# A change to a kernel

A Trainium2 kernel in raw Bass for eight cores. Each change is traced through the code before it is run; then its result is given, and at the end why.

## The inputs

The reference program's inputs, by name, type and shape, before any split over the cores:

~~~text
x: float32 [128, 64, 512]
cond_2048: float32 [128, 512]
L0_cond_coupling: float32 [512, 512]
L0_cond_bias: float32 [512]
L1_cond_W_emb: float32 [512, 1024]
L1_cond_b_emb: float32 [1024]
L1_cond_g_norm: float32 [512]
L1_cond_W_qkv: float32 [512, 1536]
L1_cond_g_q: float32 [32]
L1_cond_g_k: float32 [32]
L1_cond_W_out: float32 [512, 512]
~~~

## The kernel

This version passes the check below. Parts that the changes do not touch are left out, as marked.

~~~python
from contextlib import ExitStack
import numpy as np
import concourse.bass as bass
from concourse import mybir
F32 = mybir.dt.float32
F32R = mybir.dt.float32r
F16 = mybir.dt.float16
I32 = mybir.dt.int32
ALU = mybir.AluOpType
ACT = mybir.ActivationFunctionType
AX = mybir.AxisListType
CORES = 8
P = 128
DT, EPSILON, ALPHA, BETA, CLAMP = 0.01, 0.08, 0.7, 0.8, 20.0
HEADS, EPS = 16, 1e-6
STAGES = 4
P_SHIFT = ALPHA / BETA
def rk4_weights():
    q1, q2, q3, q4, p, drive = np.eye(6)
    half = 0.5 * DT
# ... lines 21 to 26 left out
    base = [
# ... lines 28 to 32 left out
    step = [half, half, DT, DT / 6.0]
    return step, base, p_next
def fhn_attention_program():
    B, T, N = 16, 64, 512
    C = N // P
    CB = C * B
    HALF = CB // 2
    D = N // HEADS
    HG = P // D
    G = HEADS // HG
# ... lines 43 to 46 left out
    INST = T * STAGES
# ... lines 48 to 52 left out
    STEP, BASE, PNEXT = rk4_weights()
    Q1, Q2, Q3, Q4, PP, DR = range(6)
    STEP_IN = [STEP[3], STEP[0], STEP[1], STEP[2]]
    GAIN = [[float(BASE[s][i] * STEP_IN[i] / STEP[s]) for i in range(4)] for s in range(4)]
    PGAIN = [float(BASE[s][PP] / STEP[s]) for s in range(4)]
    QTOP = [float(PNEXT[i] * STEP_IN[i]) for i in range(4)]
    PTOP = float(PNEXT[PP])
# ... lines 60 to 67 stand in the diff
    x_T = dram_in("x_T", (P, T, C, B))
    cond_T = dram_in("cond_T", (P, C, B))
    coup_T = dram_in("coup_T", (P, C, N))
# ... lines 71 to 78 left out
    out = nc.dram_tensor("out", (B, T, N), F32, kind="ExternalOutput").ap()
    x1_scratch = nc.dram_tensor("x1_scratch", (B, T, N), F32, kind="Internal").ap()
    v_scratch = nc.dram_tensor("v_scratch", (B, 2, T, N), F32, kind="Internal").ap()
    with ExitStack() as ctx:
        def sb(name, shape, dt=F32):
            return ctx.enter_context(nc.sbuf_tensor(name, shape, dt))
# ... lines 85 to 110 stand in the diff
        ps_shift, ps_gain = (psum[:, 5 + n, 0:CB].rearrange("p (c b) -> p c b", b=B) for n in range(2))
        ps_O, ps_oT, ps_Y = [psum[:, 0, :], psum[:, 6, :]], psum[:, 1, :], psum[:, 7, :]
# ... lines 113 to 118 stand in the diff
        coup_hi = sb("coup_hi", [P, C, N], F16)
        coup_lo = sb("coup_lo", [P, C, N], F16)
        coup_max = sb("coup_max", [P, C + 1])
# ... lines 122 to 137 left out
        scale = sb("scale", [P, 1])
        unscale = sb("unscale", [P, 1])
        q_scale = sb("q_scale", [P, STAGES])
        sq_scale = sb("sq_scale", [P, STAGES])
        q_limit = sb("q_limit", [P, 2])
        p_limit = sb("p_limit", [P, 2])
        x_all = sb("x_all", [P, T, CB])
        cond_sb = sb("cond_sb", [P, C, B])
# ... lines 146 to 153 stand in the diff
        q_sq = sb("q_sq", [P, CB])
        x_scaled = sb("x_scaled", [P, CB])
        drive = sb("drive", [P, CB])
        sq_limit = sb("sq_limit", [P, 1])
        p_part = sb("p_part", [P, STAGES, CB])
# ... lines 159 to 164 stand in the diff
        x1_sq = sb("x1_sq", [P, C, P])
        x1_sq_sum = sb("x1_sq_sum", [P, P])
# ... lines 167 to 206 left out
        ident_zero, ident_ready, ones_ready, half_ready, zeros_ready = (
            sem(n) for n in ("ident_zero", "ident_ready", "ones_ready", "half_ready", "zeros_ready"))
        max_ready1, maxT_ready, row_max_ready, max_spread, scale_step, scale_ready, scalars_ready = (
            sem(n) for n in ("max_ready1", "maxT_ready", "row_max_ready", "max_spread", "scale_step", "scale_ready",
                             "scalars_ready"))
        coup_hi_ready, coup_lo_ready, bias_ready = sem("coup_hi_ready"), sem("coup_lo_ready"), sem("bias_ready")
        emb_done, emb_step, emb_ready = sem("emb_done"), sem("emb_step"), sem("emb_ready")
# ... lines 214 to 224 stand in the diff
        x1_ready, x1_sq_ready, x1_sq_summed, sumsq_ready, mean_ready, rms_col_ready = (
            sem(n) for n in ("x1_ready", "x1_sq_ready", "x1_sq_summed", "sumsq_ready", "mean_ready", "rms_col_ready"))
        xg_ready, xg_hi_ready, xg_lo_ready = sem("xg_ready"), sem("xg_hi_ready"), sem("xg_lo_ready")
        x1_turned, x1_row_ready, qkv_done, shift_rows_ready = (
            sem(n) for n in ("x1_turned", "x1_row_ready", "qkv_done", "shift_rows_ready"))
# ... lines 230 to 234 left out
        qk_turned, QT_ready, KT_ready = sem("qk_turned"), sem("QT_ready"), sem("KT_ready")
        v_loaded, x1_loaded, y_stored = (
            [sem(f"{n}{k}") for k in range(2)] for n in ("v_loaded", "x1_loaded", "y_stored"))
        KT_diag_act, KT_diag_dve, S_ready, max_ready, shifted_ready, probs_ready = (
            sem(n) for n in ("KT_diag_act", "KT_diag_dve", "S_ready", "max_ready", "shifted_ready", "probs_ready"))
        sum_ready, rcp_ready, PT_ready, PT_copied, O_ready, o_ready, oT_ready = (
            sem(n) for n in ("sum_ready", "rcp_ready", "PT_ready", "PT_copied", "O_ready", "o_ready", "oT_ready"))
        oT_hi_ready, oT_lo_ready, Y_ready, Y_copied, resid_ready, y_ready = (
# ... lines 243 to 252 stand in the diff
        def halves_before(d):
            return sum(PRODUCT_HALVES[slot % 4] for slot in range(d))
        def at(slot):
            return [(tile, slot - SLOTS * (tile + 1)) for tile in range(LAST) if 0 <= slot - SLOTS * (tile + 1) < LASTS]
# ... lines 257 to 260 left out
        def to_steps(a):
            return a.unsqueeze(2).to_broadcast([P, B, TT])
        def one_in_two(a, e):
# ... lines 264 to 278 stand in the diff
        PART_PIECES = C * N // PIECE
        WQKV_AT, WOUT_AT = 5, 66
# ... lines 281 to 338 left out
        def _(pe):
            def background(slot):
                if EMB_AT <= slot < EMB_AT + 2 * C * C // EMB_PER_SLOT:
                    if slot == EMB_AT:
                        pe.wait_ge(wemb_in, 16)
                    for j in range(EMB_PER_SLOT):
                        chunk, k = divmod((slot - EMB_AT) * EMB_PER_SLOT + j, C)
                        to = (ps_shift, ps_gain)[chunk // C][:, chunk % C, :]
                        chunk = (chunk + C) % (2 * C)
                        mm = pe.matmul(to, wemb_f32[:, k, chunk * P:(chunk + 1) * P], cond_sb[:, k, :],
                                       start=(k == 0), stop=(k == C - 1))
                        if k == C - 1:
                            mm.then_inc(emb_done, 1)
                for tile, i in [(-1, slot - SHIFT_AT + QKV_AT)] + at(slot):
                    if tile >= 0 and i in SUMSQ_AT:
                        sum_squares(tile, [c for c in range(C) if SUMSQ_AT[c] == i])
                    if tile >= 0 and i == TURN_AT:
# ... lines 356 to 362 stand in the diff
                if tile:
                    pe.wait_ge(x1_row_ready, 2 * tile)
                for c in chunks:
                    pe.wait_ge(x1_sq_ready, C * tile + c + 1)
                    mm = pe.matmul(ps_sumsq, x1_sq[:, c, :], ones[:, 0:1], start=(c == 0), stop=(c == C - 1))
                    if c == C - 1:
                        mm.then_inc(sumsq_ready, 1)
            def turn(tile):
                pe.wait_ge(mean_ready, tile + 1)
                for c in range(C):
                    mm = pe.transpose(ps_tile[:, c * P:(c + 1) * P], x1_flat(tile)[:, c, :], ident[:, :])
                    if c == C - 1:
                        mm.then_inc(x1_turned, 1)
            def turn_qk(tile, part, groups, bank):
                for g in groups:
                    if g == 0:
# ... lines 379 to 384 stand in the diff
            def project(run, lo, hi):
                tile = run - 1
                for j in range(lo // 2, (hi + 1) // 2):
                    part, r = divmod(j, PRODUCTS)
# ... lines 389 to 392 left out
                    first = part == (1 if tile == LAST else 0)
# ... lines 394 to 397 left out
                    if r == 0:
                        if run == 0:
                            pe.wait_ge((emb_ready, emb_step, emb_step)[part], 1)
                            pe.wait_ge(wqkv_hi_ready, PART_PIECES * (part + 1))
                        elif run == 1:
# ... lines 403 to 410 stand in the diff
                        pe.wait_ge(wqkv_lo_ready, PART_PIECES * (part + 1))
                    mm = pe.matmul(ps_qkv[part][:, n0:n1], a[:, c, :], w[:, c, part * N + n0:part * N + n1],
                                   start=(r == 0), stop=(r == PRODUCTS - 1))
# ... lines 414 to 463 stand in the diff
            pe.wait_ge(row_max_ready, 1)
            pe.wait_ge(ones_ready, 1)
            pe.matmul(psum[:, 7, 0:1], ones[0:1, :], max_row[0:1, P:P + 1], start=True, stop=True).then_inc(max_spread, 1)
            for n in range(INST):
                couple(n)
                background(n)
# ... lines 470 to 483 left out
            def scores(i):
# ... lines 485 to 487 left out
                for g in range(G):
                    if i and g % (G // 2) == 0:
                        pe.wait_ge(shifted_ready, 2 * i - 1 + g // (G // 2))
                    for b in range(2):
                        mm = pe.matmul(ps_S[b * T:(b + 1) * T, g * HG * T:(g + 1) * HG * T],
# ... lines 493 to 496 left out
            def transpose_probs(i):
                pe.wait_ge(probs_ready, 2 * i + 2)
                for hp in range(HP):
                    mm = pe.transpose(ps_PT[:, hp * P:(hp + 1) * P],
                                      probs[:, 2 * hp:2 * hp + 2, :].rearrange("p h k -> p (h k)"), ident[:, :])
                mm.then_inc(PT_ready, 1)
            def attend(i):
# ... lines 504 to 507 left out
                for hp in range(HP):
                    for b in range(2):
                        mm = pe.matmul(ps_O[i % 2][b * T:(b + 1) * T, hp * 2 * D:(hp + 1) * 2 * D],
# ... lines 511 to 513 left out
            def transpose_o(i):
# ... lines 515 to 517 left out
                for c in range(C):
                    mm = pe.transpose(ps_oT[:, c * P:(c + 1) * P], o_row[:, c * P:(c + 1) * P], ident[:, :])
# ... lines 520 to 552 left out
        def _(act):
            to_q = [act.alloc_register(f"to_q{s}") for s in range(STAGES)]
            to_sq = [act.alloc_register(f"to_sq{s}") for s in range(STAGES)]
            def background(slot):
# ... lines 557 to 571 left out
                if slot in SHIFT_COPY_AT:
                    j = SHIFT_COPY_AT.index(slot)
                    part, half = divmod(j, 2)
# ... lines 575 to 577 left out
                for tile, i in at(slot):
# ... lines 579 to 585 left out
                    if i in ROW_AT:
                        copy_x1_row(tile, ROW_AT.index(i))
# ... lines 588 to 596 stand in the diff
                        act.wait_ge(rms_col_ready, tile + 1)
                        if tile:
                            act.wait_ge(qk_turned, 2 * tile)
                        act.activation(qk_row[:, j * PIECE:(j + 1) * PIECE], ps_qkv[part][:, half * PIECE:(half + 1) * PIECE],
                                       ACT.Copy, scale=rms_col[:, 0:1]).then_inc(qk_scaled, 1)
                    if i in V_COPY_AT:
# ... lines 603 to 615 left out
            def keep_qk(tile, part, bank, halves=range(2)):
                steps = slice(tile * TT, (tile + 1) * TT)
                act.wait_ge(qk_turned, 2 * tile + (part if tile < LAST else 1 - part) + 1)
                if tile == 0:
                    act.wait_ge(gqk_ready, 1)
                    act.wait_ge(wqkv_lo_ready, len(QKV_PIECES))
                for k in halves:
                    turned = bank[:, k * PIECE:(k + 1) * PIECE].rearrange("p (g b t) -> p g b t", g=G // 2, t=TT)
                    for g in range(G // 2):
                        if part == 0:
                            o = act.activation(QT_parts[k][:, g, :, steps], turned[:, g, :, :], ACT.Copy, scale=gqk_col[:, 0:1])
                        else:
                            o = act.activation(KT[:, k * G // 2 + g, :, steps], turned[:, g, :, :], ACT.Copy)
                    o.then_inc((QT_ready, KT_ready)[part], 1)
            def split_xg(tile, c):
# ... lines 631 to 633 left out
                act.activation(xg_hi[(tile + 1) % 2][:, c, :], xg[:, c, :], ACT.Copy).then_inc(xg_hi_ready, 1)
            def copy_x1_row(tile, half):
                cols = slice(half * PIECE, (half + 1) * PIECE)
                act.wait_ge(x1_turned, tile + 1)
# ... lines 638 to 647 stand in the diff
                act.wait_ge(q1_ready, t + 1)
                for s in range(2, STAGES):
                    act.activation(q1_part[:, s, :], q1[:, :], ACT.Copy, scale=GAIN[s][0]).then_inc(q1_part_ready, 1)
# ... lines 651 to 675 stand in the diff
                if t == 0:
                    act.reg_load(to_q[s], q_scale[0:1, s:s + 1].bitcast(I32))
                    act.reg_load(to_sq[s], sq_scale[0:1, s:s + 1].bitcast(I32))
# ... lines 679 to 690 stand in the diff
                    act.wait_ge(KT_ready, 2 * TILES)
                if i >= 2:
                    act.wait_ge(S_ready, 2 * i - 2)
                for h in range(HG // 2):
                    r = slice(h * D, (h + 1) * D)
                    o = act.activation(KT_diag[i % 2][r, :, :, h, :], KT[r, :, 2 * i:2 * i + 2, :], ACT.Copy)
# ... lines 697 to 752 left out
        def _(dve):
# ... lines 754 to 765 left out
            def background(slot):
                if slot in GS_AT:
                    scale_and_shift(GS_AT.index(slot))
                if slot in GAINS_AT:
                    head_gains(GAINS_AT.index(slot))
                for tile, i in at(slot):
                    if i == MEAN_AT:
                        mean_square(tile)
                    for j in (j for j in range(4) if HEAD_SUM_AT[j] == i):
                        sum_heads(tile, j)
# ... lines 776 to 829 left out
            def scale_and_shift(step):
# ... lines 831 to 837 left out
                else:
                    dve.wait_ge(emb_step, 1)
                    stt(gs[:, :, :], gs[:, :, :], 1.0, cols(g_norm_col[:, :]), ALU.add, ALU.mult).then_inc(emb_ready, 1)
            def head_gains(step):
                if step == 0:
                    dve.wait_ge(gcols_in, 16 * 2 * HG)
                    dve.tensor_tensor(gqk_col[:, :], gq_col[:, :], gk_col[:, :], ALU.mult).then_inc(gqk_step, 1)
                else:
# ... lines 846 to 857 stand in the diff
                                  ALU.min, ALU.max).then_inc(q1_ready, 1)
            def add_x1(t):
                tile, k = divmod(t, TT)
                dve.wait_ge(q1_ready, t + 2)
# ... lines 862 to 867 left out
            def add_to(dst, src, weight, other):
                return stt(dst, src, weight, other, ALU.mult, ALU.add)
            def add_to_p(t, s):
                if s == 0:
                    dve.wait_ge(p_sum_first, t + 1)
                else:
# ... lines 874 to 944 stand in the diff
                    dve.tensor_reduce(coup_max[:, c:c + 1], coup_f32[:, c, :], AX.X, ALU.max, apply_absolute_value=True).then_inc(max_ready1, 1)
                dve.wait_ge(max_ready1, C)
                dve.tensor_reduce(coup_max[:, C:C + 1], coup_max[:, 0:C], AX.X, ALU.max).then_inc(max_ready1, 1)
                dve.wait_ge(maxT_ready, 1)
                dve.tensor_reduce(max_row[0:1, P:P + 1], psum[0:1, 6, 0:P], AX.X, ALU.max).then_inc(row_max_ready, 1)
# ... lines 950 to 960 left out
                dve.tensor_scalar(bits(scale), bits(exponent), -1.0, float((127 + 14 + 127) * one), ALU.mult, ALU.add).then_inc(scale_ready, 1)
                then(dve.tensor_scalar(bits(unscale), bits(exponent), float(-14 * one), None, ALU.add))
                dve.wait_ge(scale_ready, 1)
# ... lines 964 to 971 stand in the diff
                    dve.wait_ge(coup_hi_ready, c + 1)
# ... lines 973 to 980 stand in the diff
            add_x1(T - 1)
            last_tile()
            S = ps_S.rearrange("p (h k) -> p h k", k=T)
            halves = [slice(half * HP, (half + 1) * HP) for half in range(2)]
            def row_max(i, half):
                h = halves[half]
                dve.wait_ge(S_ready, 2 * i + half + 1)
                dve.tensor_reduce(neg_max[:, h], S[:, h, :], AX.X, ALU.max, negate=True).then_inc(max_ready, 1)
# ... lines 989 to 1008 left out
            def split_oT(i):
                dve.wait_ge(oT_hi_ready, i + 1)
                flat = "p c n -> p (c n)"
# ... lines 1012 to 1044 left out
        def _(pool):
            def make_drive(t):
                x_wait(pool, t)
                pool.tensor_scalar(x_scaled[:, :], x_all[:, t, :], scale[:, 0:1], None, ALU.mult).then_inc(x_scaled_ready, 1)
                pool.wait_ge(x_scaled_ready, t + 1)
                pool.tensor_tensor(drive[:, :].rearrange("p (c b) -> p c b", b=B), x_scaled[:, :].rearrange("p (c b) -> p c b", b=B),
# ... lines 1051 to 1058 stand in the diff
                                   drive[:, :].unsqueeze(1).to_broadcast([P, STAGES - 1, CB]), ALU.add).then_inc(pd_ready, 1)
                pool.wait_ge(pd_ready, 2 * t + 2)
                pool.wait_ge(q1_part_ready, 2 * t + 2)
                pool.tensor_tensor(base[:, 2:STAGES, :], q1_part[:, 2:STAGES, :], pd_part[:, 2:STAGES, :], ALU.add).then_inc(base23_ready, 1)
            def head_roots(done, first, heads, pieces):
# ... lines 1064 to 1070 left out
            def norm_heads(tile, j):
                row = qk_row[:, j * PIECE:(j + 1) * PIECE].rearrange("p (h d) -> p h d", d=D)
# ... lines 1073 to 1083 left out
            def background(slot):
# ... lines 1085 to 1102 left out
                for tile, i in at(slot):
# ... lines 1104 to 1127 left out
                    for e in (e for e in range(2) if V_ADD_AT[e] == i):
                        row = one_in_two(v_row[:, e, :], e)
                        pool.wait_ge(v_scaled, 2 * tile + e + 1)
                        pool.wait_ge(shift_rows_ready, 6)
                        pool.tensor_tensor(row, row, one_in_two(shift_rows[:, 2 * N:3 * N], e), ALU.add).then_inc(v_row_ready, 1)
            def find_limit(k, side):
                pool.tensor_scalar(q_limit[:, k:k + 1], scale[:, :], side * CLAMP / STEP_IN[0], None, ALU.mult)
                pool.tensor_scalar(p_limit[:, k:k + 1], scale[:, :], side * CLAMP - P_SHIFT, None, ALU.mult).then_inc(scalars_ready, 1)
# ... lines 1136 to 1142 stand in the diff
                pool.wait_ge(bias_ready, 1)
                make_drive(0)
                pool.wait_ge(scalars_ready, 2)
                pool.tensor_tensor(sq_limit[:, :], q_limit[:, 0:1], q_limit[:, 0:1], ALU.mult).then_inc(scalars_ready, 1)
                add_drive0(0)
                for k in range(2):
                    pool.wait_ge(scalars_ready, 3 + k)
                    pool.tensor_tensor(sq_limit[:, :], sq_limit[:, :], sq_scale[:, 0:1], ALU.mult).then_inc(scalars_ready, 1)
                find_limit(1, -1.0)
            pool.memset(ident[:, :], 0.0).then_inc(ident_zero, 1)
# ... lines 1153 to 1158 stand in the diff
            start()
            for n in range(INST):
# ... lines 1161 to 1166 stand in the diff
                if s == 3 and t + 1 < T:
                    add_drive0(t + 1)
            for slot in range(INST, INST + LASTS):
                background(slot)
            root(LAST)
# ... lines 1172 to 1191 left out
def kernel(x, cond_2048, L0_cond_coupling, L0_cond_bias, L1_cond_W_emb, L1_cond_b_emb, L1_cond_g_norm,
# ... lines 1193 to 1206 left out
    for core in range(CORES):
        own = slice(core * b, (core + 1) * b)
# ... lines 1209 to 1215 left out
~~~

## The check

Each version is built for the chip and then run in the instruction-level simulator with its race detector on. The run must end, and the outputs must be finite and agree with the reference within bounds. A version can fail by a data race, a semaphore race, a deadlock, NaN or inf, wrong values, a read of memory that it has not written, or a refusal by the build. The simulator fills memory that was never written with NaN and refuses most reads of bytes that still belong to an earlier tile.

## Change 1, to the kernel above

~~~diff
--- before.py
+++ after.py
@@ -60,8 +60,7 @@
     assert all(abs(BASE[s][DR] / STEP[s] - 1.0) < 1e-12 for s in range(4)) and abs(PNEXT[DR]) < 1e-15
     for s in range(4):
         GAIN[s][s] += STEP_IN[s]
-    GAIN = [[-g for g in row] for row in GAIN]
-    QTOP = [-w for w in QTOP]
+    assert PGAIN[0] == -1.0
     nc = bass.Bass("TRN2", target_bir_lowering=False)
     def dram_in(name, shape):
         return nc.dram_tensor(name, shape, F32, kind="ExternalInput").ap()
@@ -85,26 +84,11 @@
         def sem(name):
             return ctx.enter_context(nc.semaphore(name))
         psum = ctx.enter_context(nc.psum_tensor("psum", [P, 8, 512], F32))
-        BANK, APART = 512, 256
-        BASE_FROM, SUMS_FROM = BANK, [0, 3 * BANK - APART - CB]
-        assert 2 * CB <= APART <= BANK // 2 and SUMS_FROM[1] >= 2 * BANK
-        ps_flat = psum[:, :, :].rearrange("p a n -> p (a n)")
-        def four_columns(turn, h):
-            base_from = BASE_FROM + turn * CB + h * HALF
-            first, step = min(base_from, SUMS_FROM[h]), abs(base_from - SUMS_FROM[h])
-            a = ps_flat[:, first:first + 2 * step].rearrange("p (u r) -> p u r", u=2)[:, :, 0:2 * APART]
-            return a.rearrange("p u (v x) -> p x u v", v=2)[:, 0:HALF, :, :]
-        ps_sum4 = [[four_columns(turn, h) for h in range(2)] for turn in range(2)]
-        ps_base = [ps_flat[:, BASE_FROM + turn * CB:BASE_FROM + (turn + 1) * CB] for turn in range(2)]
-        ps_own = [ps_flat[:, BASE_FROM + APART + turn * CB:BASE_FROM + APART + (turn + 1) * CB] for turn in range(2)]
-        def ps_both(chunk):
-            first = SUMS_FROM[chunk // 2]
-            a = ps_flat[:, first:first + 2 * APART].rearrange("p (k x) -> p k x", k=2)
-            return a[:, :, (chunk % 2) * B:(chunk % 2 + 1) * B]
-        def ps_hi(chunk):
-            return ps_both(chunk)[:, 0, :]
-        def ps_rest(chunk):
-            return ps_both(chunk)[:, 1, :]
+        ps_couple = [psum[:, 2 * h, 0:HALF] for h in range(2)]
+        ps_issued = psum[:, 1, 0:CB]
+        ps_turn = psum[:, 3, :]
+        def ps_chunk(chunk):
+            return psum[:, 2 * (chunk // 2), (chunk % 2) * B:(chunk % 2 + 1) * B]
         ps_tile = psum[:, 4, :]
         ps_sumsq = psum[:, 4, 0:1]
         ps_qkv = [psum[:, 5 + n, :] for n in range(3)]
@@ -113,6 +97,7 @@
         ps_S = psum[:, 2:4, :].rearrange("p a n -> p (a n)")
         ps_PT = psum[:, 4:6, :].rearrange("p a n -> p (a n)")
         ident = sb("ident", [P, P])
+        ident_16 = sb("ident_16", [P, P], F16)
         ones = sb("ones", [P, P])
         minus_half = sb("minus_half", [P, 1])
         coup_f32 = sb("coup_f32", [P, C, N])
@@ -146,8 +131,10 @@
         q_first = sb("q_first", [P, CB])
         q1 = sb("q1", [P, CB])
         stage_out = [sb(f"stage_out{s}", [P, CB]) for s in range(STAGES)]
-        tanh_hl = [sb(f"tanh_hl{k}", [P, C, 2 * B], F16) for k in range(2)]
+        tanh_step = [sb(f"tanh_step{k}", [P, CB]) for k in range(2)]
         tanh_f32 = [sb(f"tanh_f32{k}", [P, CB]) for k in range(2)]
+        tanh_first = sb("tanh_first", [P, C, B], F16)
+        tanh_moved = sb("tanh_moved", [P, C, B], F16)
         tanh_delta = sb("tanh_delta", [P, C, B], F16)
         p_state = sb("p_state", [P, CB])
         p_sum = sb("p_sum", [P, CB])
@@ -159,6 +146,8 @@
         pd_part = sb("pd_part", [P, STAGES, CB])
         q1_part = sb("q1_part", [P, STAGES, CB])
         base = sb("base", [P, STAGES, CB])
+        own = sb("own", [P, CB])
+        known = [sb(f"known{k}", [P, CB]) for k in range(2)]
         gs = sb("gs", [P, C, B])
         shift = sb("shift", [P, C, B])
         x1_tile = [sb(f"x1_tile{k}", [P, C, B, TT]) for k in range(2)]
@@ -214,11 +203,14 @@
         wqkv_hi_ready, wqkv_lo_ready = sem("wqkv_hi_ready"), sem("wqkv_lo_ready")
         wout_hi_ready, wout_lo_ready = sem("wout_hi_ready"), sem("wout_lo_ready")
         gqk_ready, gqk_step = sem("gqk_ready"), sem("gqk_step")
-        input_ready, tanh_hi_ready, tanh_f32_ready, tanh_lo_ready, coupled = (
-            sem(n) for n in ("input_ready", "tanh_hi_ready", "tanh_f32_ready", "tanh_lo_ready", "coupled"))
-        sq_ready, own_put, base_put = sem("sq_ready"), sem("own_put"), sem("base_put")
-        q1_ready, p_ready, p_part0_ready, p_part_ready, p_sum_first, p_sum_step = (
-            sem(n) for n in ("q1_ready", "p_ready", "p_part0_ready", "p_part_ready", "p_sum_first", "p_sum_step"))
+        input_ready, tanh_f32_ready, tanh_first_ready, delta_ready, coupled = (
+            sem(n) for n in ("input_ready", "tanh_f32_ready", "tanh_first_ready", "delta_ready", "coupled"))
+        issued_summed, moved_ready, moved_used, ident_16_ready = (
+            sem(n) for n in ("issued_summed", "moved_ready", "moved_used", "ident_16_ready"))
+        sq_ready, own_ready, base_ready, known_ready = (
+            sem(n) for n in ("sq_ready", "own_ready", "base_ready", "known_ready"))
+        q1_ready, p_ready, p_part_ready, p_sum_first, p_sum_step = (
+            sem(n) for n in ("q1_ready", "p_ready", "p_part_ready", "p_sum_first", "p_sum_step"))
         x_scaled_ready, drive_ready, pd_ready, q1_part_ready = (
             sem(n) for n in ("x_scaled_ready", "drive_ready", "pd_ready", "q1_part_ready"))
         base23_ready, base3_step = sem("base23_ready"), sem("base3_step")
@@ -243,10 +235,8 @@
             sem(n) for n in ("oT_hi_ready", "oT_lo_ready", "Y_ready", "Y_copied", "resid_ready", "y_ready"))
         def x_wait(eng, t):
             eng.wait_ge(x_in[t * XCH // T], 16)
-        def anew(n):
-            return n == 0 or n % 2 == 1
-        def anew_before(n):
-            return 0 if n == 0 else 1 + n // 2
+        def tanh_of(n):
+            return tanh_f32[n % 2] if n % STAGES else tanh_step[n // STAGES % 2]
         def stage_in(n):
             return q_first if n == 0 else stage_out[(n - 1) % STAGES]
         LAST = TILES - 1
@@ -264,15 +254,15 @@
             return a.rearrange("p (h e d) -> p h e d", e=2, d=D)[:, :, e, :]
         SQ_AT, SUMSQ_AT, MEAN_AT, RMS_AT, TURN_AT, ROW_AT = [2, 2, 3, 3], [4, 5, 5, 5], 6, 7, 7, [9, 10]
         XG_AT, HI_AT, LO_AT = [2, 3, 4, 4], [3, 5, 5, 6], [5, 6, 7, 7]
-        QKV_AT, PRODUCT_HALVES = 8, [3, 5, 3, 5]
+        QKV_AT, PRODUCT_HALVES, MOVED_STAGE = 8, [4, 4, 2, 4], 3
         PRODUCTS = 3 * C
-        QK_COPY_AT, V_COPY_AT = [14, 14, 21, 21], [26, 27]
-        QK_ADD_AT, V_ADD_AT = [15, 15, 22, 24], [29, 29]
-        HEAD_SQ_AT, HEAD_SUM_AT, HEAD_ROOT_AT, HEAD_NORM_AT = [17, 17, 25, 25], [18, 22, 26, 30], [19, 23, 27, 31], [20, 25, 28, 33]
-        QT_AT, KT_AT, QT_COPY_AT, KT_COPY_AT = [27, 27, 27, 28], [34, 35, 35, 35], 29, 37
+        QK_COPY_AT, V_COPY_AT = [15, 16, 22, 23], [29, 30]
+        QK_ADD_AT, V_ADD_AT = [16, 17, 23, 24], [31, 32]
+        HEAD_SQ_AT, HEAD_SUM_AT, HEAD_ROOT_AT, HEAD_NORM_AT = [18, 19, 25, 26], [20, 24, 28, 32], [21, 25, 29, 33], [22, 27, 30, 35]
+        QT_AT, KT_AT, QT_COPY_AT, KT_COPY_AT = [29, 29, 31, 31], [37, 37, 39, 39], 32, 40
         LASTS = KT_COPY_AT + 1
-        EMB_AT, EMB_PER_SLOT, GS_AT, SHIFT_HI_AT, SHIFT_LO_AT, SHIFT_AT = 1, 2, [12, 17, 18], [14, 15, 16, 17], [15, 17, 19, 21], 18
-        SHIFT_COPY_AT = [25, 26, 31, 32, 44, 45]
+        EMB_AT, EMB_PER_SLOT, GS_AT, SHIFT_HI_AT, SHIFT_LO_AT, SHIFT_AT = 1, 2, [12, 17, 18], [14, 15, 16, 17], [15, 17, 19, 21], 20
+        SHIFT_COPY_AT = [27, 28, 34, 35, 44, 45]
         PIECE = 256
         QKV_PIECES = [(c, j) for j in range(3 * N // PIECE) for c in range(C)]
         OUT_PIECES = [(c, j) for j in range(N // PIECE) for c in range(C)]
@@ -356,7 +346,7 @@
                         turn(tile)
                     for part, slots in ((0, QT_AT), (1, KT_AT)):
                         if tile >= 0 and i in slots:
-                            turn_qk(tile, part, [g for g in range(G) if slots[g] == i], ps_qkv[0])
+                            turn_qk(tile, part, [g for g in range(G) if slots[g] == i], ps_turn)
                     if QKV_AT <= i and halves_before(i - QKV_AT) < 2 * 3 * PRODUCTS:
                         project(tile + 1, halves_before(i - QKV_AT), min(halves_before(i - QKV_AT + 1), 2 * 3 * PRODUCTS))
             def sum_squares(tile, chunks):
@@ -379,6 +369,8 @@
                         pe.wait_ge(qk_normed, 4 * tile + 2 * (part if tile < LAST else 1 - part) + 2)
                         if part and tile < LAST:
                             pe.wait_ge(QT_ready, 2 * tile + 2)
+                        if part == 0 and 0 < tile < LAST:
+                            pe.wait_ge(KT_ready, 2 * tile)
                     mm = pe.transpose(bank[:, g * P:(g + 1) * P], qk_row[:, part * N + g * P:part * N + (g + 1) * P], ident[:, :])
                     if g == G - 1:
                         mm.then_inc(qk_turned, 1)
@@ -403,8 +395,6 @@
                             pe.wait_ge(shift_rows_ready, 2 * (part + 1))
                         elif part < 2:
                             pe.wait_ge(qk_scaled, len(QK_COPY_AT) * (tile - 1) + 2 * (part + 1))
-                            if part == 0:
-                                pe.wait_ge(KT_ready, 2 * tile)
                         else:
                             pe.wait_ge(v_scaled, 2 * tile)
                     if run == 0 and r == C:
@@ -414,50 +404,35 @@
                     if r == PRODUCTS - 1 and n1 == N:
                         mm.then_inc(qkv_done, 1)
             def couple(n):
-                hl = tanh_hl[anew_before(n) % 2]
                 first, second = range(2), range(2, C)
-                def lo_products(ks, chunks):
-                    for k in ks:
-                        if n == 0:
-                            pe.wait_ge(coup_lo_ready, k + 1)
-                        for chunk in chunks:
-                            pe.matmul(ps_hi(chunk), coup_lo[:, k, chunk * P:(chunk + 1) * P], hl[:, k, 0:B],
-                                      start=(k == 0 and chunk == chunks[0]), stop=False, skip_group_check=True)
-                def hi_products(ks, chunks):
+                def products(w, x, ks, chunks, anew=False):
                     for k in ks:
                         for chunk in chunks:
-                            mm = pe.matmul(ps_both(chunk), coup_hi[:, k, chunk * P:(chunk + 1) * P],
-                                           hl[:, k, :].rearrange("p (h b) -> p h b", h=2), start=False,
-                                           stop=(k == C - 1 and chunk == chunks[-1]), skip_group_check=True)
+                            mm = pe.matmul(ps_chunk(chunk), w[:, k, chunk * P:(chunk + 1) * P], x[:, k, :],
+                                           start=(anew and k == 0 and chunk % 2 == 0), stop=(k == C - 1), skip_group_check=True)
                     return mm
-                def delta_products(ks, chunks):
-                    for k in ks:
-                        for chunk in chunks:
-                            mm = pe.matmul(ps_rest(chunk), coup_hi[:, k, chunk * P:(chunk + 1) * P], tanh_delta[:, k, :],
-                                           start=False, stop=(k == C - 1 and chunk == chunks[-1]), skip_group_check=True)
-                    return mm
-                if anew(n):
-                    pe.wait_ge(tanh_hi_ready, 2 * anew_before(n) + 1)
-                    lo_products(first, first)
-                    pe.wait_ge(input_ready, 2 * n + 2)
-                    lo_products(first, second)
-                    pe.wait_ge(tanh_hi_ready, 2 * anew_before(n) + 2)
-                    lo_products(second, first)
-                    lo_products(second, second)
-                    pe.wait_ge(tanh_lo_ready, 2 * n + 1)
-                    hi_products(first, first)
-                    pe.wait_ge(tanh_lo_ready, 2 * n + 2)
-                    hi_products(second, first).then_inc(coupled, 1)
-                    hi_products(first, second)
-                    hi_products(second, second).then_inc(coupled, 1)
-                else:
-                    pe.wait_ge(tanh_lo_ready, 2 * n + 1)
-                    delta_products(first, first)
-                    pe.wait_ge(tanh_lo_ready, 2 * n + 2)
-                    delta_products(second, first).then_inc(coupled, 1)
-                    pe.wait_ge(input_ready, 2 * n + 2)
-                    delta_products(first, second)
-                    delta_products(second, second).then_inc(coupled, 1)
+                def sum_issued(x, anew=False):
+                    return pe.matmul(ps_issued, ident_16[:, :], x[:, :, :].rearrange("p c b -> p (c b)"),
+                                     start=anew, stop=True, skip_group_check=True)
+                if n == 0:
+                    pe.wait_ge(tanh_first_ready, 1)
+                    pe.wait_ge(coup_hi_ready, C)
+                    products(coup_hi, tanh_first, range(C), range(C), anew=True)
+                    pe.wait_ge(ident_16_ready, 1)
+                    sum_issued(tanh_first, anew=True)
+                    pe.wait_ge(coup_lo_ready, C)
+                    products(coup_lo, tanh_first, range(C), range(C))
+                pe.wait_ge(input_ready, 2 * n + 2)
+                if n % STAGES == MOVED_STAGE and n > STAGES:
+                    pe.wait_ge(moved_ready, n // STAGES)
+                    products(coup_lo, tanh_moved, range(C), range(C)).then_inc(moved_used, 1)
+                pe.wait_ge(delta_ready, 2 * n + 1)
+                products(coup_hi, tanh_delta, first, first)
+                products(coup_hi, tanh_delta, first, second)
+                pe.wait_ge(delta_ready, 2 * n + 2)
+                products(coup_hi, tanh_delta, second, first).then_inc(coupled, 1)
+                products(coup_hi, tanh_delta, second, second).then_inc(coupled, 1)
+                sum_issued(tanh_delta).then_inc(issued_summed, 1)
             pe.wait_ge(ident_ready, 1)
             pe.wait_ge(max_ready1, C + 1)
             pe.transpose(psum[0:1, 6, 0:P], coup_max[:, C:C + 1], ident[:, :]).then_inc(maxT_ready, 1)
@@ -588,9 +563,9 @@
                     for j in (j for j in range(4) if HEAD_SQ_AT[j] == i):
                         square_heads(tile, j)
                     if i == QT_COPY_AT:
-                        keep_qk(tile, 0, ps_qkv[0])
+                        keep_qk(tile, 0, ps_turn)
                     if i == KT_COPY_AT:
-                        keep_qk(tile, 1, ps_qkv[0])
+                        keep_qk(tile, 1, ps_turn)
                     for j in (j for j in range(4) if QK_COPY_AT[j] == i):
                         part, half = divmod(j, 2)
                         act.wait_ge(qkv_done, 3 * (tile + 1) + part + 1)
@@ -638,10 +613,8 @@
                 if tile:
                     act.wait_ge(x1_stored, 16 * tile)
                 act.activation(x1_row[:, cols], ps_tile[:, cols], ACT.Copy).then_inc(x1_row_ready, 1)
-            def split_p0(t):
+            def split_p(t):
                 act.wait_ge(p_ready, t + 1)
-                act.activation(p_part[:, 0, :], p_state[:, :], ACT.Copy, scale=PGAIN[0]).then_inc(p_part0_ready, 1)
-            def split_p(t):
                 for s in range(1, STAGES):
                     act.activation(p_part[:, s, :], p_state[:, :], ACT.Copy, scale=PGAIN[s]).then_inc(p_part_ready, 1)
             def split_q1(t):
@@ -651,25 +624,16 @@
             def start_p(t):
                 act.activation(p_sum[:, :], p_state[:, :], ACT.Copy, scale=PTOP).then_inc(p_sum_first, 1)
             def tanh(n):
-                src = stage_in(n)
-                half = lambda a, h: a[:, h * HALF:(h + 1) * HALF]
-                def high(h):
-                    act.activation(tanh_hl[anew_before(n) % 2][:, 2 * h:2 * h + 2, 0:B],
-                                   half(src, h).rearrange("p (c b) -> p c b", b=B), ACT.Tanh, scale=to_q[n % STAGES]).then_inc(tanh_hi_ready, 1)
-                if anew(n):
-                    act.wait_ge(input_ready, 2 * n + 1)
-                    high(0)
-                    act.wait_ge(input_ready, 2 * n + 2)
-                    act.activation(tanh_f32[n % 2][:, :], src[:, :], ACT.Tanh, scale=to_q[n % STAGES]).then_inc(tanh_f32_ready, 2)
-                    high(1)
-                else:
-                    for h in range(2):
-                        act.wait_ge(input_ready, 2 * n + h + 1)
-                        act.activation(half(tanh_f32[n % 2], h), half(src, h), ACT.Tanh, scale=to_q[n % STAGES]).then_inc(tanh_f32_ready, 1)
+                t, s = divmod(n, STAGES)
+                if s == 0 and t >= 2:
+                    act.wait_ge(moved_ready, t - 1)
+                for h in range(2):
+                    half = slice(h * HALF, (h + 1) * HALF)
+                    act.wait_ge(input_ready, 2 * n + h + 1)
+                    act.activation(tanh_of(n)[:, half], stage_in(n)[:, half], ACT.Tanh, scale=to_q[s]).then_inc(tanh_f32_ready, 1)
             act.wait_ge(scale_ready, 1)
             for c in range(C):
                 act.activation(coup_hi[:, c, :], coup_f32[:, c, :], ACT.Copy, scale=scale[:, 0:1]).then_inc(coup_hi_ready, 1)
-            split_p0(0)
             act.wait_ge(scalars_ready, 1)
             for n in range(INST):
                 t, s = divmod(n, STAGES)
@@ -679,12 +643,10 @@
                 tanh(n)
                 act.activation(q_sq[:, :], stage_in(n)[:, :], ACT.Square, scale=to_sq[s]).then_inc(sq_ready, 1)
                 if s == 0:
+                    split_p(t)
                     start_p(t)
-                    split_p(t)
                     split_q1(t)
                 background(n)
-                if s == 3 and t + 1 < T:
-                    split_p0(t + 1)
             def spread_KT(i):
                 if i == 0:
                     act.wait_ge(zeros_ready, 3)
@@ -846,12 +808,11 @@
                     dve.wait_ge(gqk_step, 1)
                     dve.tensor_scalar(gqk_col[:, :], gqk_col[:, :], float(D) * float(D) ** -0.5, None, ALU.mult).then_inc(gqk_ready, 1)
             def gather(n, h):
-                t, s = divmod(n, STAGES)
+                half = slice(h * HALF, (h + 1) * HALF)
                 if h == 0:
-                    dve.wait_ge(base_put, n + 1)
-                    dve.wait_ge(own_put, n + 1)
+                    dve.wait_ge(known_ready, n + 1)
                 dve.wait_ge(coupled, 2 * n + h + 1)
-                dve.tensor_reduce(stage_out[s][:, h * HALF:(h + 1) * HALF], ps_sum4[n % 2][h], AX.XY, ALU.add, negate=True).then_inc(input_ready, 1)
+                dve.tensor_tensor(stage_out[n % STAGES][:, half], ps_couple[h], known[n % 2][:, half], ALU.add).then_inc(input_ready, 1)
             def clip_q(t):
                 dve.wait_ge(input_ready, 2 * STAGES * t + 2)
                 dve.tensor_scalar(q1[:, :], stage_out[STAGES - 1][:, :], q_limit[:, 0:1], q_limit[:, 1:2],
@@ -874,71 +835,87 @@
                     dve.wait_ge(p_sum_step, STAGES * t + s)
                 src = q1 if s == 0 else stage_out[s - 1]
                 add_to(p_sum[:, :], src[:, :], QTOP[s], p_sum[:, :]).then_inc(p_sum_step, 1)
-            def tanh_low(n, h):
-                chunks = slice(2 * h, 2 * h + 2)
-                by_chunk = lambda a: a[:, h * HALF:(h + 1) * HALF].rearrange("p (c b) -> p c b", b=B)
-                if not anew(n):
-                    dve.wait_ge(tanh_f32_ready, 2 * n + h + 1)
-                    dve.tensor_tensor(tanh_delta[:, chunks, :], by_chunk(tanh_f32[n % 2]), by_chunk(tanh_f32[(n - 1) % 2]),
-                                      ALU.subtract).then_inc(tanh_lo_ready, 1)
-                    return
-                if h == 0:
-                    dve.wait_ge(tanh_f32_ready, 2 * n + 2)
+            def tanh_change(n, h):
+                chunks, half = slice(2 * h, 2 * h + 2), slice(h * HALF, (h + 1) * HALF)
+                by_chunk = lambda a: a.rearrange("p (c b) -> p c b", b=B)
+                if n == 0:
+                    dve.wait_ge(tanh_first_ready, 1)
+                    issued = tanh_first[:, chunks, :]
                 else:
-                    dve.wait_ge(tanh_hi_ready, 2 * anew_before(n) + 2)
-                hl = tanh_hl[anew_before(n) % 2]
-                dve.tensor_tensor(hl[:, chunks, B:2 * B], by_chunk(tanh_f32[n % 2]), hl[:, chunks, 0:B], ALU.subtract).then_inc(tanh_lo_ready, 1)
-            def put_base(n, q, weight, other):
-                add_to(ps_base[n % 2], q[:, :], weight, other).then_inc(base_put, 1)
-            def first_stage(t):
+                    if h == 0:
+                        dve.wait_ge(issued_summed, n)
+                    issued = by_chunk(ps_issued[:, half])
+                dve.wait_ge(tanh_f32_ready, 2 * n + h + 1)
+                dve.tensor_tensor(tanh_delta[:, chunks, :], by_chunk(tanh_of(n)[:, half]), issued, ALU.subtract).then_inc(delta_ready, 1)
+            def find_known(n):
+                dve.wait_ge(base_ready, n + 1)
+                dve.wait_ge(own_ready, n + 1)
+                dve.tensor_tensor(known[n % 2][:, :], base[:, n % STAGES, :], own[:, :], ALU.subtract).then_inc(known_ready, 1)
+            def find_own(n):
+                t, s = divmod(n, STAGES)
+                dve.wait_ge(sq_ready, n + 1)
+                if s == 0:
+                    dve.wait_ge(q1_ready, t + 1)
+                    if t == 0:
+                        dve.wait_ge(scalars_ready, 6)
+                    stt(own[:, :], q_sq[:, :], sq_limit[:, 0:1], q1[:, :], ALU.min, ALU.mult).then_inc(own_ready, 1)
+                else:
+                    stt(own[:, :], q_sq[:, :], -GAIN[s][s], stage_out[s - 1][:, :], ALU.add, ALU.mult).then_inc(own_ready, 1)
+            def clip_p(t):
+                dve.wait_ge(p_sum_step, STAGES * (t + 1))
+                dve.tensor_scalar(p_state[:, :], p_sum[:, :], p_limit[:, 0:1], p_limit[:, 1:2], ALU.min, ALU.max).then_inc(p_ready, 1)
+            def stage0(t):
                 n = STAGES * t
-                dve.wait_ge(input_ready, 2 * n + 2)
+                background(n)
                 if t:
                     clip_q(t)
-                tanh_low(n, 0)
-                tanh_low(n, 1)
+                else:
+                    dve.wait_ge(tanh_f32_ready, 2)
+                    dve.tensor_copy(tanh_first[:, :, :].rearrange("p c b -> p (c b)"), tanh_of(0)[:, :]).then_inc(tanh_first_ready, 1)
+                tanh_change(n, 0)
+                tanh_change(n, 1)
                 dve.wait_ge(pd_ready, 2 * t + 1)
                 dve.wait_ge(q1_ready, t + 1)
-                put_base(n, q1, GAIN[0][0], pd_part[:, 0, :])
-                dve.wait_ge(sq_ready, n + 1)
-                if t == 0:
-                    dve.wait_ge(scalars_ready, 6)
-                stt(ps_own[n % 2], q_sq[:, :], sq_limit[:, 0:1], q1[:, :], ALU.min, ALU.mult).then_inc(own_put, 1)
-            def put_own(t, s):
-                dve.wait_ge(sq_ready, STAGES * t + s + 1)
-                stt(ps_own[(STAGES * t + s) % 2], q_sq[:, :], GAIN[s][s], stage_out[s - 1][:, :], ALU.add, ALU.mult).then_inc(own_put, 1)
-            def later_stage(t, s):
-                n = STAGES * t + s
-                if s == 1:
-                    add_to_p(t, 0)
-                    dve.wait_ge(pd_ready, 2 * t + 2)
-                    put_base(n, q1, GAIN[1][0], pd_part[:, 1, :])
-                elif s == 2:
-                    dve.wait_ge(base23_ready, t + 1)
-                    put_base(n, stage_out[0], GAIN[2][1], base[:, 2, :])
-                    add_to_p(t, 1)
-                else:
-                    dve.wait_ge(base3_step, t + 1)
-                    put_base(n, stage_out[1], GAIN[3][2], base[:, 3, :])
-                    add_to_p(t, 2)
-                if s == 3:
-                    add_to_p(t, 3)
-                tanh_low(n, 0)
-                tanh_low(n, 1)
-                put_own(t, s)
-                if s == 1 and t:
+                add_to(base[:, 0, :], q1[:, :], GAIN[0][0], pd_part[:, 0, :]).then_inc(base_ready, 1)
+                find_own(n)
+                find_known(n)
+            def stage1(t):
+                n = STAGES * t + 1
+                if t:
                     add_x1(t - 1)
-                elif s == 2:
-                    add_to(base[:, 3, :], stage_out[0][:, :], GAIN[3][1], base[:, 3, :]).then_inc(base3_step, 1)
-                elif s == 3:
-                    dve.wait_ge(p_sum_step, STAGES * (t + 1))
-                    dve.tensor_scalar(p_state[:, :], p_sum[:, :], p_limit[:, 0:1], p_limit[:, 1:2], ALU.min, ALU.max).then_inc(p_ready, 1)
-            def stage(n):
-                t, s = divmod(n, STAGES)
-                if s == 0:
-                    first_stage(t)
-                else:
-                    later_stage(t, s)
+                add_to_p(t, 0)
+                background(n)
+                tanh_change(n, 0)
+                tanh_change(n, 1)
+                find_own(n)
+                dve.wait_ge(pd_ready, 2 * t + 2)
+                add_to(base[:, 1, :], q1[:, :], GAIN[1][0], pd_part[:, 1, :]).then_inc(base_ready, 1)
+                find_known(n)
+            def stage2(t):
+                n = STAGES * t + 2
+                dve.wait_ge(input_ready, 2 * n)
+                dve.wait_ge(base23_ready, t + 1)
+                add_to(base[:, 2, :], stage_out[0][:, :], GAIN[2][1], base[:, 2, :]).then_inc(base_ready, 1)
+                add_to_p(t, 1)
+                background(n)
+                tanh_change(n, 0)
+                tanh_change(n, 1)
+                find_own(n)
+                add_to(base[:, 3, :], stage_out[0][:, :], GAIN[3][1], base[:, 3, :]).then_inc(base3_step, 1)
+                find_known(n)
+            def stage3(t):
+                n = STAGES * t + 3
+                dve.wait_ge(input_ready, 2 * n)
+                dve.wait_ge(base3_step, t + 1)
+                add_to(base[:, 3, :], stage_out[1][:, :], GAIN[3][2], base[:, 3, :]).then_inc(base_ready, 1)
+                add_to_p(t, 2)
+                background(n)
+                tanh_change(n, 0)
+                tanh_change(n, 1)
+                find_own(n)
+                add_to_p(t, 3)
+                find_known(n)
+                clip_p(t)
             def find_scale():
                 for c in range(C):
                     dve.wait_ge(coup_in[c], 16)
@@ -964,8 +941,8 @@
                 dve.wait_ge(cond_in, 16)
                 flat = cond_sb[:, :, :].rearrange("p c b -> p (c b)")
                 dve.tensor_scalar(p_state[:, :], flat, -P_SHIFT, scale[:, 0:1], ALU.add, ALU.mult).then_inc(p_ready, 1)
-                dve.tensor_scalar(q_first[:, :], flat, scale[:, 0:1], -1.0 / STEP_IN[0], ALU.mult, ALU.mult).then_inc(input_ready, 2)
-                dve.tensor_scalar(q1[:, :], flat, scale[:, 0:1], -1.0 / STEP_IN[0], ALU.mult, ALU.mult).then_inc(q1_ready, 1)
+                dve.tensor_scalar(q_first[:, :], flat, scale[:, 0:1], 1.0 / STEP_IN[0], ALU.mult, ALU.mult).then_inc(input_ready, 2)
+                dve.tensor_scalar(q1[:, :], flat, scale[:, 0:1], 1.0 / STEP_IN[0], ALU.mult, ALU.mult).then_inc(q1_ready, 1)
                 dve.wait_ge(cols_in, 48)
                 dve.tensor_scalar(bias_s[:, :], bias_col[:, :], -P_SHIFT, scale[:, 0:1], ALU.add, ALU.mult).then_inc(bias_ready, 1)
                 for c in range(C):
@@ -973,8 +950,7 @@
                     stt(coup_lo[:, c, :], coup_f32[:, c, :], scale[:, 0:1], coup_hi[:, c, :], ALU.mult, ALU.subtract).then_inc(coup_lo_ready, 1)
             find_scale()
             for n in range(INST):
-                stage(n)
-                background(n)
+                (stage0, stage1, stage2, stage3)[n % STAGES](n // STAGES)
                 gather(n, 0)
                 gather(n, 1)
             clip_q(T)
@@ -1051,8 +1027,14 @@
                                    bias_s[:, :].unsqueeze(2).to_broadcast([P, C, B]), ALU.add).then_inc(drive_ready, 1)
             def add_drive0(t):
                 pool.wait_ge(drive_ready, t + 1)
-                pool.wait_ge(p_part0_ready, t + 1)
-                pool.tensor_tensor(pd_part[:, 0, :], p_part[:, 0, :], drive[:, :], ALU.add).then_inc(pd_ready, 1)
+                pool.wait_ge(p_ready, t + 1)
+                pool.tensor_tensor(pd_part[:, 0, :], drive[:, :], p_state[:, :], ALU.subtract).then_inc(pd_ready, 1)
+            def find_moved(t):
+                pool.wait_ge(tanh_f32_ready, 2 * STAGES * t + 2)
+                if t >= 2:
+                    pool.wait_ge(moved_used, t - 1)
+                pool.tensor_tensor(tanh_moved[:, :, :].rearrange("p c b -> p (c b)"), tanh_step[t % 2][:, :],
+                                   tanh_step[(t - 1) % 2][:, :], ALU.subtract).then_inc(moved_ready, 1)
             def add_drive(t):
                 pool.wait_ge(p_part_ready, 3 * t + 3)
                 pool.tensor_tensor(pd_part[:, 1:STAGES, :], p_part[:, 1:STAGES, :],
@@ -1136,7 +1118,7 @@
             def start():
                 pool.wait_ge(scale_step, 4)
                 for s in range(STAGES):
-                    pool.tensor_scalar(q_scale[:, s:s + 1], unscale[:, :], -STEP_IN[s], None, ALU.mult)
+                    pool.tensor_scalar(q_scale[:, s:s + 1], unscale[:, :], STEP_IN[s], None, ALU.mult)
                     last = pool.tensor_scalar(sq_scale[:, s:s + 1], unscale[:, :], (STEP_IN[s] ** 3 / 3.0) ** 0.5, None, ALU.mult)
                 last.then_inc(scalars_ready, 1)
                 find_limit(0, 1.0)
@@ -1153,6 +1135,8 @@
             pool.wait_ge(ident_zero, 1)
             pool.affine_select(out=ident[:, :], in_=ident[:, :], compare_op=ALU.not_equal, fill=1.0,
                                base=0, pattern=[[-1, P]], channel_multiplier=1).then_inc(ident_ready, 1)
+            pool.wait_ge(ident_ready, 1)
+            pool.tensor_copy(ident_16[:, :], ident[:, :]).then_inc(ident_16_ready, 1)
             pool.memset(ones[:, :], 1.0).then_inc(ones_ready, 1)
             pool.memset(minus_half[:, :], -0.5).then_inc(half_ready, 1)
             pool.memset(v_row[:, :, :], 0.0).then_inc(zeros_ready, 1)
@@ -1161,6 +1145,8 @@
                 t, s = divmod(n, STAGES)
                 if s == 2 and t + 1 < T:
                     make_drive(t + 1)
+                if s == 1 and t:
+                    find_moved(t)
                 background(n)
                 if s == 0:
                     add_drive(t)
~~~

### Trace

1. The diff, hunk by hunk.
- Signs: GAIN and QTOP are no longer negated; `assert PGAIN[0] == -1.0` is added.
- PSUM: the four-column sums go. `ps_couple` is banks 0 and 2, `ps_issued` bank 1, `ps_turn` bank 3.
- SBUF: ident_16, tanh_step, tanh_first, tanh_moved, own and known are added; tanh_hl is removed.
- Semaphores: tanh_hi/lo, own_put, base_put and p_part0 go; nine others come.
- Slot tables: QKV, QK, HEAD, QT/KT and SHIFT are shifted; LASTS becomes 41.
- PE: turn_qk uses bank 3 with a new KT_ready wait; project drops one; couple is rewritten.
- ACT: split_p0 is removed, split_p precedes start_p, tanh is rewritten.
- DVE: gather adds two operands; four stage functions each call background early.
- Pool: add_drive0 reads p_state; find_moved, ident_16 and positive q_scale are new.

2. Signs. Formerly q was stored negated and gather negated the sum. Now `known = base - own`, with own = (q_sq − GAIN[s][s])·q for s ≥ 1, so known holds base + GAIN·q − q³/3. At s = 0, base carries GAIN[0][0]·q1 and own only the limited cube. The q_scale sign follows, and q_limit is symmetric. Lines 862-867 of add_x1 are left out, so their use of a scale is not visible. The signs that can be read agree.

3. PSUM accumulation. At n = 0, k = 0, chunk 0 starts bank 0 and chunk 2 starts bank 2. Chunks 1 and 3 write disjoint columns with cleared bits, so they overwrite, as the Trainium skill's PSUM page states. Every later matmul adds. `sum_issued(tanh_first, anew=True)` starts bank 1, and later identity products add the fp16 deltas exactly as issued. Each remainder is therefore corrected at the next stage. coup_lo follows tanh_first plus tanh_moved, once per step; its lag multiplies only the small low part, and no gross value error appears.

4. Bank collisions and delta reuse. Does PE write bank 0 while gather reads it? `coupled` reaches 2n+1 at the last bank 0 product; after it PE writes bank 2, then bank 1. The next bank 0 write follows `pe.wait_ge(input_ready, 2 * n + 2)`. The initial 2 plus two per stage make that value mean both earlier gathers ended. Bank 1 is read after issued_summed n and rewritten after delta_ready 2n+2. The skill's tensor page has matmuls complete in program order, so issued_summed also frees tanh_delta. Closed.

5. DVE orders. base_ready rises once per stage, and find_known waits for both base_ready and own_ready at n+1. stage2 waits input_ready 2n = 8t+4, which gather(4t,1) produces, before reading stage_out[0]. stage3 waits 8t+6 before stage_out[1]. stage_out[2] is covered by sq_ready n+1, since ACT waited on input_ready 2n+2. q_sq is overwritten only after a gather, which followed own_ready and known_ready. Closed.

6. moved and tanh_step. At t = 1, n = 5, find_moved waits tanh_f32_ready 10 and raises moved_ready to 1; PE at n = 7 waits 1. At t = 2, ACT waits moved_ready 1 before overwriting tanh_step[0], and pool at n = 9 waits moved_used 1, raised at n = 7. The last pair is n = 253 and n = 255 with value 63. Closed by `act.wait_ge(moved_ready, t - 1)`.

7. p_state. add_drive0(t+1) waits p_ready t+2, the initial increment plus clip_p(0..t). The next clip_p follows pd_ready, p_part_ready through pool, and p_sum_first, so all three readers are done. split_p(t) waits p_ready before start_p overwrites p_sum. Closed.

8. gather, and tanh_change from n = 1 on, each take one PSUM and one SBUF input, legal for VectorE. Pool touches SBUF only. The growth is about 1.3 KiB per partition, so no total is formed.

9. Projection slots. Cumulative halves for 4, 4, 2, 4: 24 at d = 6 (i = 14), past 48 at d = 13 (i = 21), 72 at d = 20 (i = 28). Copies at 15/16, 22/23 and 29/30 come later. The shift run ends at slot 40, and its copies at 27, 28, 34, 35, 44, 45 follow each part.

10. Bank 3 turning. Tile k turns QT at 29 and 31 and copies at 32; KT turns at 37 and 39 and copies at 40. Part 1 waits QT_ready 2·tile+2, part 0 waits KT_ready 2·tile. qk_row is refilled at next-tile slot 15 behind qk_turned. scores into banks 2-3 need KT_diag, and spread_KT waits KT_ready 2·TILES. Closed for the printed lines; LAST's own turning bank is left out.

11. Is the early DVE background safe? It now precedes tanh_change(n), so it must not need PE's background of the same slot. MEAN at 6 uses SUMSQ at 5, GS at 17 uses products ended at 16. HEAD_SUM at 20, 24, 28, 32 uses squares at 18, 19, 25, 26. At s = 0, ACT's background also waits behind clip_q through split_q1, but those squares lie in earlier slots. No same-slot cycle is visible.

12. The end of the loops. TT = 8, SLOTS = 32, INST = 256 and LAST = 7. Tile 6 begins at slot 224. `HEAD_SUM_AT` now ends in 32, so `sum_heads(6, 3)` falls at slot 224 + 32 = 256. It formerly fell at 254. The DVE loop is `for n in range(INST)`, whose last slot is 255. After it come `clip_q(T)`, `add_x1(T - 1)` and `last_tile()`, with no further background call among the printed calls.

13. Do the other engines reach those slots? Pool does: `for slot in range(INST, INST + LASTS): background(slot)`. It performs the root of tile 6, j = 3 at slot 257 and the norm at 259. Before the change PE and ACT also had work past 255 (KT_AT 34, KT_COPY_AT 37), while every DVE slot visible in the old tables was at most 30. Only HEAD_SUM newly crosses the DVE end.

14. Consequence. Pool's root at 257 needs a sum that the printed DVE program does not issue. qk_normed then stays short, PE's `pe.wait_ge(qk_normed, 4 * tile + 2 * ... + 2)` for tile 6 part 1 needs 28 and stops, and KT_ready never reaches 2·TILES. LAST's qk_row copies wait qk_turned 14, so LAST cannot supply the missing count through them. The body of DVE last_tile() and the head_roots waits are left out; a tail inside last_tile() would remove the stall.

15. Weighing. The stage pipeline, banks, moved term and signs close. The one open place is sum_heads(6, 3), pushed onto slot 256 past the visible DVE loop; its absence leaves pool, PE and ACT waiting. The forecast is a deadlock near the end, with the unseen body of last_tile() as the main reservation.

Verdict before the run: it deadlocks (chance of passing: 42 in 100).

### Result

The version deadlocked.

~~~text
DeadlockException: Deadlock detected!
simulate(): machine quiescent with 5 timeline(s) still parked — deadlock:
  Core 0: DVE waits for PE, PE waits for PL, PL waits for DVE.
  Core 0: DVE is stuck at I-15913 (EventSemaphore, just before kernel.py:721): sumsq_ready (Sem165) is 7 and must be >= 8. PE I-7006 (Matmult, kernel.py:450) would add 1, but comes 17 instructions after I-6989, where PE is stuck.
  Core 0: PE is stuck at I-6989 (EventSemaphore, just before kernel.py:374): qk_normed (Sem185) is 27 and must be >= 28. PL I-17704 (TensorTensor, kernel.py:1057) would add 1, but comes 7 instructions after I-17697, where PL is stuck; 2 more instructions would add to it.
  Core 0: PL is stuck at I-17697 (EventSemaphore, just before kernel.py:1048): qk_sum_ready (Sem182) is 27 and must be >= 28. DVE I-15923 (TensorReduce, kernel.py:776) would add 2, but comes 10 instructions after I-15913, where DVE is stuck; 1 more instruction would add to it.
  Core 0: SP is stuck at I-104 (EventSemaphore, just before kernel.py:299): x1_row_ready (Sem172) is 14 and must be >= 16. ACT I-10021 (Activation, kernel.py:615) would add 1, but comes 13 instructions after I-10008, where ACT is stuck; 1 more instruction would add to it.
  Core 0: ACT is stuck at I-10008 (EventSemaphore, just before kernel.py:603): qk_turned (Sem186) is 13 and must be >= 14. PE I-6994 (Matmult, kernel.py:374) would add 1, but comes 5 instructions after I-6989, where PE is stuck; 2 more instructions would add to it.
~~~

## Trying a fix

Steps 12 to 14 found it: the message shows Pool missing `qk_sum_ready` 28, the sum of tile 6, j = 3, at slot 256. `last_tile()` supplies none before waiting for `sumsq_ready` 8. Slot 31 puts it at 255, inside the DVE loop, before the root at 33.

~~~diff
--- before.py
+++ after.py
@@ -259,5 +259,5 @@
         QK_COPY_AT, V_COPY_AT = [15, 16, 22, 23], [29, 30]
         QK_ADD_AT, V_ADD_AT = [16, 17, 23, 24], [31, 32]
-        HEAD_SQ_AT, HEAD_SUM_AT, HEAD_ROOT_AT, HEAD_NORM_AT = [18, 19, 25, 26], [20, 24, 28, 32], [21, 25, 29, 33], [22, 27, 30, 35]
+        HEAD_SQ_AT, HEAD_SUM_AT, HEAD_ROOT_AT, HEAD_NORM_AT = [18, 19, 25, 26], [20, 24, 28, 31], [21, 25, 29, 33], [22, 27, 30, 35]
         QT_AT, KT_AT, QT_COPY_AT, KT_COPY_AT = [29, 29, 31, 31], [37, 37, 39, 39], 32, 40
         LASTS = KT_COPY_AT + 1
~~~

Every entry of `HEAD_SUM_AT` is now at most 31, so tile 6 is summed by slot 255. The squares at 26 and the previous norm at 30 lie in earlier slots, so the move adds no visible cycle. Pool can then raise `qk_normed` to 28 and release PE, ACT and DVE. What remains is the part that the deadlock hid: the turning bank and waits of `LAST`, which are left out, and the values. Chance of passing: 83 in 100.

The patched version passed the check.

The run confirms that moving the sum of tile 6 back inside the DVE loop removes the deadlock and that no second fault fails the check; the patched version was not run on a chip. The patch cures the fault. It gives up one slot of the later placement of the fourth head sum, for each of the tiles 0 to 6 that `at` places, and keeps the rest of the change. The concern about `LAST` rested on left-out lines and did not come true.

## Why change 1 failed

The rule comes from the code and the message: a count that no reachable instruction adds leaves its wait unmet. Before the change the last entry of `HEAD_SUM_AT` was 30, which put the fourth sum of tile 6 at slot 254, inside `for n in range(INST)`. A chip would hang too, since the Trainium skill's page on debugging hangs names unsatisfiable semaphore waits as a cause.

The trace in hindsight. Steps 12 and 13 decided it, and step 14 then reached the PE wait that the message reports. Recounted and correct: the 24, 48 and 72 halves at i = 14, 21 and 28; the nine new semaphores; the growth of 1280 bytes; `moved_ready` 63 at n = 255.

Step 14 rested on the left-out DVE `last_tile()` and the `head_roots` waits, and said so. The result settles that doubt: DVE parks inside its tail with tile 6's sum still missing. The left-out `add_x1` lines of step 2 and LAST's turning bank of step 10 stay unprinted, though the patched version passes without touching them.

To carry over. When a slot table of a software pipeline is shifted, add each new entry to the first slot of the last tile that the table places (here tile 6, since `at` leaves out `LAST`). Then check, engine by engine, that a loop calling `background` reaches that slot, or that the engine's tail does the work before any wait that depends on it.
